# A change to a kernel

A Trainium2 kernel in raw Bass. Each change is traced through the code before it is run; then its result is given, and at the end why.

## The inputs

From the reference program:

~~~python
kernel_name = 'mk_decoder_preln_d4_seqx_r8_54ed21'
~~~

The reference program's inputs, by name, type and shape:

~~~text
x: float32 [4, 256, 256]
ctx_2048: float32 [4, 256, 256]
L0_attn_Wq: float32 [256, 512]
L0_attn_Wk: float32 [256, 256]
L0_attn_Wv: float32 [256, 256]
L0_attn_Wo: float32 [512, 256]
L0_ffn_up_kernel: float32 [256, 1024]
L0_ffn_up_bias: float32 [1024]
L0_ffn_down_kernel: float32 [1024, 256]
L0_ffn_down_bias: float32 [256]
L1_attn_ln1_g: float32 [256]
L1_attn_ln1_b: float32 [256]
L1_attn_ln2_g: float32 [256]
L1_attn_ln2_b: float32 [256]
L1_attn_tm_w: float32 [256]
L1_attn_tm_u: float32 [256]
L1_attn_tm_mu_r: float32 [256]
L1_attn_tm_mu_k: float32 [256]
L1_attn_tm_mu_v: float32 [256]
L1_attn_tm_Wr: float32 [256, 256]
L1_attn_tm_Wk: float32 [256, 256]
L1_attn_tm_Wv: float32 [256, 256]
L1_attn_tm_Wout: float32 [256, 256]
L1_attn_cm_mu_r: float32 [256]
L1_attn_cm_mu_k: float32 [256]
L1_attn_cm_Wr: float32 [256, 256]
L1_attn_cm_Wk: float32 [256, 256]
L1_attn_cm_Wv: float32 [256, 256]
L1_xattn_gamma: float32 []
L1_ffn_down_w: float32 [256, 128]
L1_ffn_down_b: float32 [128]
L1_ffn_up_w: float32 [128, 256]
L1_ffn_up_b: float32 [256]
L1_ffn_router_w: float32 [256, 8]
L1_ffn_router_b: float32 [8]
L1_ffn_shared_w1: float32 [128, 128]
L1_ffn_shared_b1: float32 [128]
L1_ffn_shared_w2: float32 [128, 128]
L1_ffn_shared_b2: float32 [128]
L1_ffn_core_w: float32 [256, 256]
L1_ffn_core_b: float32 [256]
L1_ffn_e0_w1: float32 [128, 128]
L1_ffn_e0_b1: float32 [128]
L1_ffn_e0_w2: float32 [128, 128]
L1_ffn_e0_b2: float32 [128]
L1_ffn_e1_w1: float32 [128, 256]
L1_ffn_e1_b1: float32 [256]
L1_ffn_e1_w2: float32 [256, 128]
L1_ffn_e1_b2: float32 [128]
L1_ffn_e2_w1: float32 [128, 384]
L1_ffn_e2_b1: float32 [384]
L1_ffn_e2_w2: float32 [384, 128]
L1_ffn_e2_b2: float32 [128]
L1_ffn_e3_w1: float32 [128, 512]
L1_ffn_e3_b1: float32 [512]
L1_ffn_e3_w2: float32 [512, 128]
L1_ffn_e3_b2: float32 [128]
L1_ffn_e4_w1: float32 [128, 128]
L1_ffn_e4_b1: float32 [128]
L1_ffn_e4_w2: float32 [128, 128]
L1_ffn_e4_b2: float32 [128]
L1_ffn_e5_w1: float32 [128, 256]
L1_ffn_e5_b1: float32 [256]
L1_ffn_e5_w2: float32 [256, 128]
L1_ffn_e5_b2: float32 [128]
L1_ffn_e6_w1: float32 [128, 384]
L1_ffn_e6_b1: float32 [384]
L1_ffn_e6_w2: float32 [384, 128]
L1_ffn_e6_b2: float32 [128]
L1_ffn_e7_w1: float32 [128, 512]
L1_ffn_e7_b1: float32 [512]
L1_ffn_e7_w2: float32 [512, 128]
L1_ffn_e7_b2: float32 [128]
L2_attn_wq: float32 [256, 256]
L2_attn_wk: float32 [256, 64]
L2_attn_wv: float32 [256, 64]
L2_attn_wo: float32 [256, 256]
L2_ffn_router_w: float32 [16, 256]
L2_ffn_w_gate: float32 [16, 256, 176]
L2_ffn_w_up: float32 [16, 256, 176]
L2_ffn_w_down: float32 [16, 176, 256]
L2_ffn_sh_gate: float32 [256, 704]
L2_ffn_sh_up: float32 [256, 704]
L2_ffn_sh_down: float32 [704, 256]
L2_ffn_sh_gate_w: float32 [256, 1]
L3_attn_wq: float32 [256, 256]
L3_attn_wk: float32 [256, 64]
L3_attn_wv: float32 [256, 64]
L3_attn_wo: float32 [256, 256]
L3_xattn_w: float32 [256]
L3_xattn_u: float32 [256]
L3_ffn_W_up: float32 [1024, 256]
L3_ffn_W_gate: float32 [1024, 256]
L3_ffn_W_down: float32 [256, 1024]
~~~

## The kernel

This version passes the check below. Parts that the changes do not touch are left out, as marked.

~~~python
from contextlib import ExitStack
import numpy as np
import concourse.bass as bass
from concourse import mybir
F32 = mybir.dt.float32
BF16 = mybir.dt.bfloat16
U32 = mybir.dt.uint32
ALU = mybir.AluOpType
ACT = mybir.ActivationFunctionType
AX = mybir.AxisListType.X
P = 128
B, T, D = 4, 256, 256
# ... lines 13 to 47 left out
    at, n = {}, 0
    for name, size in sizes.items():
        at[name] = (n, size)
# ... lines 51 to 62 left out
HEADS = {8: (0, 2, 1, 3), 16: (0, 1), 32: (0,)}
# ... lines 64 to 69 left out
C_AT, C_N = columns(C_SIZES)
def shape_constants():
    c = np.zeros((P, C_N), np.float32)
    def put(name, a):
        at, n = C_AT[name]
# ... lines 75 to 79 left out
    for hd, paired in ((32, False), (8, True), (16, False)):
# ... lines 81 to 88 left out
        cols = np.zeros((P, r, 32))
# ... lines 90 to 110 left out
def build_decoder(nc, x, ctx, wa, wb, wl, w2s, w2u, w2d, vec, rowv, const, out):
# ... lines 112 to 120 left out
    CXT = sb("CXT", [P, KD, B * T])
# ... lines 122 to 124 left out
    CST = sb("CST", [P, C_N])
    identb = sb("identb", [P, P], BF16)
# ... lines 127 to 129 left out
    PS = es.enter_context(nc.psum_tensor("PS", [P, 8, 512], F32))
# ... lines 131 to 133 left out
    def part(store, at, name, k=None):
# ... lines 135 to 143 left out
    cst = lambda name, k=None: part(CST, C_AT, name, k)
    ident = cst("ident")
    def tok(a):
        return a.rearrange("b (h p) d -> p (b h) d", p=P)
    names = ["x_in0", "x_in1", "ctx_in", "ident_in", "const_in", "a_in", "kernels_in", "b_in", "late_in", "ctx_copied",
             "abs_sums", "abs_total",
             "stats", "moments", "std", "rstd", "normed", "turned", "ht",
             "q_largest", "q_powers", "q_scaled", "q_signed", "q_steps", "q_summed", "q_kept", "q_turned", "q_copied",
# ... lines 152 to 155 left out
             "at_scores", "at_max", "at_parts", "at_turned", "at_shift", "at_shifted", "at_exp", "at_masked", "at_values", "at_pv", "at_copied",
             "at_inv", "at_out", "at_added",
             "cap_scores", "cap_tanh", "cap_exp", "cap_masked", "cap_pv", "cap_copied", "cap_inv", "cap_wide", "cap_scaled", "cap_out", "cap_added",
             "maxima", "gaps", "excess", "keep_exp", "key_exp", "new_exp", "old_exp", "key_values", "totals", "old_sums",
             "new_values", "old_values", "denominators", "numerators", "inverse", "quotients",
             "mx_ready", "mx_summed", "mx_std", "mx_rstd", "mx_normed", "mx_based", "mx_turned", "mx_padded", "mx_diff", "mx_mixed", "mx_r", "mx_k",
             "mx_v", "mx_sig", "mx_gated", "mx_vals", "mx_out", "mx_kept", "mx_ck", "mx_cr", "mx_relu", "mx_squared", "mx_gate", "mx_cv",
             "part_first", "part_rest", "part_second", "part_third", "pr_first", "pr_rest", "pr_second", "pr_third",
             "out_done"] + [f"w_slot{j}" for j in range(RING2)] + [f"out_slot{j}" for j in range(RINGE)] + [f"x_slot{j}" for j in range(RINGX)]
    S = {n: sem(n) for n in names}
# ... lines 166 to 172 stand in the diff
        OVER[f"weights{j}"] = (f"gates_back{j}", 16)
    OVER["ups_in"] = (f"gates_back{RINGW}", 16)
    for name, (before, ended) in OVER.items():
        S[name] = S[before]
# ... lines 177 to 181 left out
    def loads(sp):
# ... lines 183 to 185 left out
        last = A_AT["wr"][0]
# ... lines 187 to 195 left out
        sp.dma_start(ROW[:], rowv.to_broadcast([P, R_N])).then_inc(S["b_in"], 16)
# ... lines 197 to 209 left out
    def norm_steps(st, src, dst, dstT=None, first=False, rows=None, pre=None, copies=None, parts=None, tbank=None, begun=True):
        tag = str(nc.next_id())
        tmp = lambda name, shape: st.enter_context(nc.sbuf_tensor(name + tag, shape, F32))
# ... lines 213 to 218 left out
        turned = lambda g: PS[:, tbank(g), :].rearrange("p (k n) -> p k n", k=KD)
# ... lines 220 to 249 left out
        def apply(dve, g):
            dve.wait_ge(S["std"], d["std"] + g + 1)
            dve.reciprocal(rstd[:, two(g)], std[:, two(g)]).then_inc(S["rstd"], 1)
# ... lines 253 to 256 left out
        def rest_of(dve, g):
            dve.wait_ge(S["part_first"], d["part_first"] + g + 1)
            dve.tensor_tensor(left(g), turned(g), split(0, g), ALU.subtract).then_inc(S["part_rest"], 1)
# ... lines 260 to 272 left out
        def root(act, g):
# ... lines 274 to 276 left out
            act.activation(std[:, two(g)], mom[:, two(g), 1], ACT.Sqrt, bias=cst("eps")).then_inc(S["std"], 1)
        def copy(act, g):
            act.wait_ge(S["turned"], d["turned"] + g + 1)
            if parts is None:
                act.activation(left(g), turned(g), ACT.Copy).then_inc(S["ht"], 1)
            else:
                act.activation(split(0, g), turned(g), ACT.Copy).then_inc(S["part_first"], 1)
# ... lines 284 to 296 left out
        def product(pe, g):
            lhs, rhs, nk = rows
            for t in (2 * g, 2 * g + 1):
                for k in range(nk):
                    last = pe.matmul(PS[:, 4 + g, t % 2 * D:(t % 2 + 1) * D], lhs(k, t), rhs(k), start=k == 0, stop=k == nk - 1)
                last.then_inc(S["o_proj"], 1)
        def turn(pe, g):
# ... lines 304 to 310 left out
            last.then_inc(S["turned"], 1)
# ... lines 312 to 329 left out
    def capped_attention(QT, KT, V, wo, scale, softcap, after):
        UNITS = 4
        NQ = B * UNITS
# ... lines 333 to 335 left out
        with ExitStack() as st:
            def tmp(name, shape, dt=F32):
                return st.enter_context(nc.sbuf_tensor(name + tag, shape, dt))
            PT = tmp("PT", [P, 6, 2, 512])
# ... lines 340 to 344 left out
            values = lambda g: PS[:, 4 + g % 2, 0:T]
            sums = lambda b: PS[:, 6 + b % 2, 0:T]
            outs = lambda b: PS[:, (7, 6, 6, 7)[b], :].rearrange("p (t n) -> p t n", t=2)
            with nc.Block() as block:
                @block.tensor
                def _(pe):
                    def score(p):
# ... lines 352 to 354 left out
                        for n in range(2):
                            for h in range(2):
# ... lines 357 to 359 left out
                                last = pe.matmul(scores(p)[:, h, n * T:n * T + T - n * P], k, q, start=True, stop=True,
                                                 skip_group_check=True, tile_position=(at, 0))
                        last.then_inc(S["cap_scores"], 1)
                    def product(g):
                        b, u = quad(g)
                        pe.wait_ge(S["cap_masked"], d["cap_masked"] + 2 * g + 2)
                        if g >= 2:
                            pe.wait_ge(S["cap_copied"], d["cap_copied"] + g - 1)
                        if u == 0 and b >= 2:
                            pe.wait_ge(S["cap_inv"], d["cap_inv"] + b - 1)
                        if u == 0 and b == 3:
                            pe.wait_ge(S["cap_added"], 1)
                        for what in range(2):
                            for n in range(2):
                                for s in range(4):
                                    at = 32 * s
                                    src = PT[:, (2 * g + s // 2) % 6, s % 2, n * T:n * T + T - n * P]
                                    if what == 0:
                                        lhs = V[:, 2 * b + n, (u // 2) * P + at:(u // 2) * P + at + 32]
                                        last = pe.matmul(values(g)[at:at + 32, n * P:T], lhs, src, start=n == 0, stop=n == 1,
                                                         skip_group_check=True, tile_position=(0, at))
                                    else:
                                        last = pe.matmul(sums(b)[at:at + 32, n * P:T], ones8[:, u, :], src,
                                                         start=u == 0 and n == 0, stop=u == UNITS - 1 and n == 1,
                                                         skip_group_check=True, tile_position=(0, at))
                        last.then_inc(S["cap_pv"], 1)
                    def out_product(b):
                        pe.wait_ge(S["cap_scaled"], d["cap_scaled"] + UNITS * (b + 1))
# ... lines 388 to 410 left out
                def _(act):
                    def tanh(p):
# ... lines 413 to 415 left out
                        act.activation(PT[:, p % 6, :, 0:384], scores(p), ACT.Tanh, scale=scale / softcap).then_inc(S["cap_tanh"], 1)
# ... lines 417 to 445 left out
                def _(dve):
# ... lines 447 to 453 left out
                    for g in range(NQ):
                        b, u = quad(g)
                        dve.wait_ge(S["cap_pv"], d["cap_pv"] + g + 1)
                        dve.tensor_copy(QT[:, u, b * T:(b + 1) * T], values(g)).then_inc(S["cap_copied"], 1)
                        if u == UNITS - 1:
                            dve.reciprocal(RD[:, b % 2], sums(b)).then_inc(S["cap_inv"], 1)
                            dve.wait_ge(S["cap_inv"], d["cap_inv"] + b + 1)
                            if b:
                                dve.wait_ge(S["cap_scaled"], d["cap_scaled"] + UNITS * b)
                            for v in range(UNITS):
                                dve.stream_shuffle(RB[:, v, :], RD[:, b % 2], [8 * v] * 32).then_inc(S["cap_wide"], 1)
                        if g >= 10 and g % UNITS == 2:
                            add(g // UNITS - 2)
                    add(B - 2)
                    add(B - 1)
            for name, k in (("cap_scores", NPAIR), ("cap_tanh", NPAIR), ("cap_exp", NPAIR), ("cap_masked", NPAIR),
                            ("cap_pv", NQ), ("cap_copied", NQ), ("cap_inv", B), ("cap_wide", NQ), ("cap_scaled", NQ)):
                done[name] += k
    def shifted_attention(hd, causal, scale, queries, keys, values, output, gamma=None, norm=None, ready=None, prepare=None,
                          loads=None, after=None):
        order = HEADS[hd]
        r = len(order)
        UNITS = 2 * B
        NQ = UNITS * r
        W = 384 if causal else 512
        spans = [(0, T), (P if causal else 0, T)]
        d = dict(done)
        tag = str(nc.next_id())
        with ExitStack() as st:
            def tmp(name, shape, dt=F32):
                return st.enter_context(nc.sbuf_tensor(name + tag, shape, dt))
            PT = tmp("PT", [P, 3, 4, 512])
            MX = tmp("MX", [P, 2, 2, P], BF16 if r == 1 else F32)
            OD = tmp("OD", [P, 2, 2 * T])
            if r == 1:
                M4, R4, S4 = (tmp(x, [P, 2, 2, 4]) for x in ("MA", "MB", "MC"))
# ... lines 490 to 501 stand in the diff
            setup = 1 + (1 if r == 1 else 0) + (2 if causal else 0)
            done["dve_chain"] += setup
            st_bank = lambda g, k: 4 + (4 * g + k) % 3
            st_slot = lambda k: (2, 3, 0, 1)[k]
            with nc.Block() as block:
# ... lines 507 to 511 left out
                def _(pe):
                    def score(g, half):
                        U, v = place(g)
                        if ready is not None and v == 0 and half == 0:
                            ready(pe, U)
                        if g:
# ... lines 518 to 524 stand in the diff
                            n = P * (m + 1) if causal else T
                            for s in slots[half]:
                                steps.append((m, s, n))
                        return U, v, steps
                    def score_step(g, U, v, m, s, n):
                        rows = slice(32 * s, 32 * s + 32)
                        return pe.matmul(PS[:, s, m * T:m * T + n], queries(U, v)[rows, m * P:(m + 1) * P],
                                         keys(U, v)[rows, 0:n], start=True, stop=True, skip_group_check=True,
                                         tile_position=(32 * s, 0))
                    def shifted_wait(g, half):
                        pair = 2 * g + half
                        if half == 0:
                            pe.wait_ge(S["at_shift"], d["at_shift"] + g + 1)
                        if pair >= 1:
                            pe.wait_ge(S["at_exp"], d["at_exp"] + 2 * pair - 1)
                    def shifted_step(g, half, n, j):
                        U, v = place(g)
# ... lines 542 to 544 left out
                        lo, hi = spans[n]
                        bank = PS[:, st_bank(g, k), n * T:n * T + hi - lo]
                        last = pe.matmul(bank, keys(U, v)[rows, n * P:(n + 1) * P], queries(U, v)[rows, lo:hi], start=n == 0,
                                         stop=r > 1, skip_group_check=True, tile_position=(32 * s, 0))
                        return last
                    def subtract_step(g, half, j):
# ... lines 551 to 553 left out
                        parts = MR[rows, g % 2].rearrange("p (a n) -> p a n", a=1).to_broadcast([32, 2, T])
                        return pe.matmul(PS[:, st_bank(g, k), :].rearrange("p (a n) -> p a n", a=2), onesb[rows], parts,
                                         start=False, stop=True, skip_group_check=True, tile_position=(32 * s, 0))
# ... lines 557 to 573 left out
                        if gt is not None:
                            last_t.then_inc(S["at_shifted"], 1)
                    idle = lambda g: 7 if norm is None or g >= 0 else 4
                    def turn(g):
                        if r == 1:
# ... lines 579 to 596 stand in the diff
                            lo, hi = spans[n]
# ... lines 598 to 609 stand in the diff
                        if what:
                            last.then_inc(S["at_pv"], 1)
                    if norm is not None:
                        warm(pe, 0, 24)
                    for g in range(-2, NQ + 1):
# ... lines 615 to 629 stand in the diff
                    if after is not None:
                        for b in range(B):
                            pe.wait_ge(S["at_out"], d["at_out"] + 2 * (b + 1))
                            after["product"](pe, b)
                @block.vector
                def _(dve):
                    dve.memset(MX[:], 0.0).then_inc(S["dve_chain"], 1)
                    if r == 1:
                        dve.memset(onesb[:], 1.0).then_inc(S["dve_chain"], 1)
                    if causal:
                        dve.memset(TRI[:, 0:P], 0.0).then_inc(S["dve_chain"], 1)
                        dve.tensor_scalar(TRI[:, P:T], cst("tril"), -1.0, -NEG, ALU.add, ALU.mult).then_inc(S["dve_chain"], 1)
# ... lines 642 to 645 left out
                    def maxima(g, half):
                        dve.wait_ge(S["at_scores"], d["at_scores"] + 2 * g + half + 1)
                        ps = PS[:, 2 * half:2 * half + 2, :]
                        if causal:
                            for s in slots[half]:
                                for m in range(2):
                                    at = 32 * s + spare(g)
                                    last = dve.tensor_tensor_reduce(
                                        junk[:, s, m * P:m * T + P], PS[:, s, m * T:m * T + (m + 1) * P], TRI[:, (1 - m) * P:T], 1.0, NEG,
                                        ALU.add, ALU.max, MX[:, g % 2, m, at:at + 1])
                            last.then_inc(S["at_max"], 1)
                            return
                        if r == 1:
                            mx = M4[:, g % 2].rearrange("p m s -> p s m")[:, 2 * half:2 * half + 2, :]
                        else:
                            mx = MX[:, g % 2].rearrange("p m (s c) -> p s m c", s=4)[:, 2 * half:2 * half + 2, :, spare(g)]
                        dve.tensor_reduce(mx, ps.rearrange("p s (m n) -> p s m n", m=2), AX, ALU.max).then_inc(S["at_max"], 1)
                    def parts(g):
                        col = lambda c: MX[:, g % 2].rearrange("p m (s c) -> p m s c", s=4)[:, :, :, c]
# ... lines 665 to 670 left out
                        for n, step in enumerate(steps):
                            if n:
                                dve.wait_ge(S["at_parts"], d["at_parts"] + 5 * g + n)
                            step().then_inc(S["at_parts"], 1)
                    def shift(g):
                        U, v = place(g)
                        dve.wait_ge(S["at_turned"], d["at_turned"] + g + 1)
                        if r == 1:
                            if g >= 2:
                                dve.wait_ge(S["at_shifted"], d["at_shifted"] + 2 * g - 2)
# ... lines 681 to 696 stand in the diff
                                norm["apply"](dve, 2)
                            if norm is not None and g == -1:
                                norm["apply"](dve, 3)
                            if r == 1:
# ... lines 701 to 707 left out
                def _(act):
                    def exp(g, k):
                        i = 4 * g + k
                        act.wait_ge(S["at_shifted"], d["at_shifted"] + 2 * g + k // 2 + 1)
                        if g >= 3:
                            act.wait_ge(S["at_pv"], d["at_pv"] + g - 2)
                        act.activation(PT[:, g % 3, st_slot(k), 0:W], PS[:, st_bank(g, k), 0:W], ACT.Exp, scale=scale
                                       ).then_inc(S["at_exp"], 1)
                    def copy(U):
                        act.wait_ge(S["at_pv"], d["at_pv"] + r * (U + 1))
                        if U >= 2:
                            act.wait_ge(S["at_out"], d["at_out"] + U - 1)
                        if gamma is None:
                            act.activation(OD[:, U % 2], PS[:, 7, :], ACT.Copy).then_inc(S["at_copied"], 1)
                        else:
                            act.activation(OD[:, U % 2, 0:T], PS[:, 7, 0:T], ACT.Copy, scale=gamma)
                            act.activation(OD[:, U % 2, T:2 * T], PS[:, 7, T:2 * T], ACT.Copy).then_inc(S["at_copied"], 1)
                    if norm is not None:
                        norm["scalar"](act, MEASURED)
                    for g in range(NQ + 1):
                        if g < NQ:
# ... lines 729 to 734 left out
                            after["root"](act, b)
                @block.gpsimd
                def _(pool):
                    def stage_values(U):
# ... lines 739 to 765 stand in the diff
                        stage_values(0)
                        stage_values(1)
                    for g in range(NQ + 3):
                        if r > 1 and g >= 2 and (g - 2) % r == r - 1 and (g - 2) // r + 2 < UNITS:
                            stage_values((g - 2) // r + 2)
# ... lines 771 to 783 stand in the diff
        sin = cst(f"sin{hd}", 1)
        nchunk = CH // T
        CTX = TT // 2
        BUF = 4
# ... lines 788 to 790 left out
        with ExitStack() as st:
            tag = str(nc.next_id())
            def tmp(name, shape, dt=F32):
                return st.enter_context(nc.sbuf_tensor(name + tag, shape, dt))
# ... lines 795 to 800 left out
            def context_turn(pe, g):
                if g == 0:
                    pe.wait_ge(S["ctx_in"], 16)
                else:
                    pe.wait_ge(S["q_copied"], 2 * g)
                for k in range(KD):
                    for i in range(2):
                        last = pe.transpose(PS[:, 5, k * T + i * P:k * T + (i + 1) * P],
                                            CX[:, 2 * g + i, k * P:(k + 1) * P], ident)
                last.then_inc(S["turned"], 1)
            def context_copy(act, g):
                act.wait_ge(S["turned"], d["turned"] + g + 1)
                act.activation(CXT[:, :, g * T:(g + 1) * T], PS[:, 5, :].rearrange("p (k n) -> p k n", k=KD),
                               ACT.Copy).then_inc(S["ctx_copied"], 1)
            with nc.Block() as block:
# ... lines 816 to 819 left out
                def _(pe):
# ... lines 821 to 849 left out
                    pe.wait_ge(S["ctx_copied"], CTX)
# ... lines 851 to 867 left out
                def _(pool):
                    pool.wait_ge(S["const_in"], 16)
                    for n, (_, dst, j, c) in enumerate(work):
# ... lines 871 to 876 left out
                        pool.tensor_tensor(dst[:, j, c * CH:(c + 1) * CH], RC[:, n % BUF], RS[:, n % BUF], ALU.add).then_inc(S["rope_sum"], 1)
# ... lines 878 to 899 left out
    def project_paired(w, hd, V, spread, arrived=None, **norm_of):
# ... lines 901 to 985 left out
    def grouped_attention(layer, w, hd, scale, arrived=None, turned=False, copies=None, **norm_of):
# ... lines 987 to 990 left out
        with ExitStack() as s2:
            V = H
# ... lines 993 to 1001 left out
            shifted_attention(hd, True, scale,
                              queries=lambda U, v: QM[:, v, U % 2, span(U)],
                              keys=lambda U, v: KS[:, v % 2, U % 2, span(U)],
                              values=lambda U, n: V[:, U // 2 * 2 + n, U % 2 * P:(U % 2 + 1) * P],
                              output=lambda U: (QT[:, U % 2, span(U)], False), after=later)
        return st, later
    def self_attention(layer, w, nq, hd, scale, softcap, arrived, beside):
# ... lines 1009 to 1011 left out
        V = st.enter_context(nc.sbuf_tensor(f"V{layer}", [P, TT, D], F32))
        project(w, nq, hd, QT, KT, V, beside, arrived, first=masks)
# ... lines 1014 to 1016 left out
    def cross_attention(hd, gamma=None, norm=None, loads=None):
        shifted_attention(hd, False, float(hd) ** -0.5,
                          queries=lambda U, v: H[:, U, :], keys=lambda U, v: CX[:, U, :],
                          values=lambda U, n: CXT[:, n, U * P:(U + 1) * P],
# ... lines 1021 to 1024 left out
    def quantise_fp4():
# ... lines 1026 to 1028 left out
        order = (0, 1, 2, 3, 4, 6, 5, 7)
# ... lines 1030 to 1035 left out
        at = {}
# ... lines 1037 to 1043 left out
        def largest(dve, m):
            if m == 0:
                dve.wait_ge(S["kernels_in"], 16)
            dve.tensor_reduce(per(0, m), grp(piece(order[m])), AX, ALU.max, apply_absolute_value=True).then_inc(S["q_largest"], 1)
        def powers(dve):
# ... lines 1049 to 1056 left out
            dve.reciprocal(c, b).then_inc(S["q_powers"], 1)
# ... lines 1058 to 1070 left out
        def steps_of(dve, m):
# ... lines 1072 to 1074 left out
            for j, (middle, rise) in enumerate(STEPS):
                dve.tensor_scalar(at["steps"][:, m % 2, j, :], at["sizes"][:, m], middle, rise, ALU.is_ge, ALU.mult).then_inc(S["q_steps"], 1)
        def summed(pe, m):
            if m >= 2:
                pe.wait_ge(S["q_kept"], m - 1)
            pe.wait_ge(S["q_steps"], len(STEPS) * (m + 1))
# ... lines 1081 to 1090 left out
        def turned_over(pe, i, bank):
            g = TURNS[i]
            pe.wait_ge(S["q_kept"], NEED[i] + 1)
            if i in (0, 2, 4):
                pe.wait_ge(S["ctx_copied"], i // 2 + 1)
            if i in (1, 3, 5):
                pe.wait_ge(S["q_copied"], i)
            for j in range(4):
# ... lines 1099 to 1104 left out
                last = pe.matmul(PS[:, bank, j * P:(j + 1) * P], rounded(m)[:, at0:at0 + P], identb[:], start=True, stop=True,
                                 skip_group_check=True)
            last.then_inc(S["q_turned"], 1)
        def copied(act, i, bank):
            g = TURNS[i]
            act.wait_ge(S["q_turned"], i + 1)
            if g < 4:
                dst, src = up0[:, g // 2, 4 * (g % 2) * P:(4 * (g % 2) + 4) * P], PS[:, bank, :]
            else:
                dst, src = dn0[:, 2 * (g - 4):2 * (g - 4) + 2, :], PS[:, bank, :].rearrange("p (f n) -> p f n", f=2)
            act.activation(dst, src, ACT.Copy).then_inc(S["q_copied"], 1)
# ... lines 1116 to 1136 left out
    def mlp(n, up, down, bias, **norm_of):
        tag = str(nc.next_id())
        with ExitStack() as st:
            def tmp(name, shape, dt=F32):
                return st.enter_context(nc.sbuf_tensor(name + tag, shape, dt))
# ... lines 1142 to 1146 left out
            with nc.Block() as block:
                @block.tensor
                def _(pe):
# ... lines 1150 to 1159 left out
                    def go_down(i, c):
                        pe.wait_ge(S["pr_third"], d["pr_third"] + NCH * i + c + 1)
                        for q in range(TPC):
                            t = c * TPC + q
                            for j in range(3):
                                last = pe.matmul(PS[:, 4 + t // 2, (t % 2) * D:(t % 2 + 1) * D], AP_[:, j, c, q * P:(q + 1) * P],
                                                 down(i), start=i == 0 and t % 2 == 0 and j == 0, stop=i == n - 1 and j == 2,
                                                 skip_group_check=True)
# ... lines 1168 to 1221 left out
    def mixing():
# ... lines 1223 to 1225 left out
        with ExitStack() as st:
            def tmp(name, shape, dt=F32):
                return st.enter_context(nc.sbuf_tensor(name + tag, shape, dt))
# ... lines 1229 to 1240 left out
            cols = lambda g: slice(g * T, (g + 1) * T)
# ... lines 1242 to 1246 left out
            with nc.Block() as block:
                @block.vector
                def _(dve):
# ... lines 1250 to 1260 left out
                    def norm_twice(g):
                        dve.wait_ge(S["mx_std"], 2 * g + 2)
                        dve.reciprocal(rstd[:, 0:2, two(g)], std[:, 0:2, two(g)]).then_inc(S["mx_rstd"], 1)
# ... lines 1264 to 1279 left out
                    def gate_values(g):
                        dve.wait_ge(S["mx_sig"], 3 * (g + 1))
                        r = RR[:, :, cols(g)]
                        dve.tensor_tensor(r, r, EK[:, :, cols(g)], ALU.mult).then_inc(S["mx_gated"], 1)
# ... lines 1284 to 1289 left out
                    def norm_out(g):
                        dve.wait_ge(S["mx_std"], 2 * B + g + 1)
                        dve.reciprocal(rstd[:, 2, two(g)], std[:, 2, two(g)]).then_inc(S["mx_rstd"], 1)
# ... lines 1293 to 1337 left out
                def _(pe):
# ... lines 1339 to 1345 left out
                    def product(g, n, w, bank):
                        for j in range(KD):
                            for k in range(KD):
                                last = pe.matmul(PS[:, bank, j * T:(j + 1) * T], w[:, k, j * P:(j + 1) * P], XM[:, n, k, g, :],
                                                 start=k == 0, stop=k == KD - 1)
                        return last
# ... lines 1352 to 1491 left out
    def experts1():
        E = E1
# ... lines 1494 to 1499 left out
        with ExitStack() as st:
            def tmp(name, shape, dt=F32):
                return st.enter_context(nc.sbuf_tensor(name + tag, shape, dt))
            G, LG, PRB, RK = (tmp(x, [P, TT, E]) for x in ("G", "LG", "PRB", "RK"))
# ... lines 1504 to 1516 left out
            with nc.Block() as block:
# ... lines 1518 to 1611 left out
                def _(dve):
# ... lines 1613 to 1632 left out
                    mine = PRB[:].rearrange("p t (e a) -> p t e a", a=1).to_broadcast([P, TT, E, E])
                    theirs = PRB[:].rearrange("p t (a e) -> p t a e", a=1).to_broadcast([P, TT, E, E])
                    low = cst(f"lower{E}").rearrange("p (a e f) -> p a (e f)", a=1, e=E).to_broadcast([P, TT, E * E])
# ... lines 1636 to 1677 left out
    def experts2(sums, over_partitions, scales, replace):
# ... lines 1679 to 1683 left out
        for name, before in reused.items():
            S[name] = S[before]
            done[name] = done[before]
        with ExitStack() as st:
            def tmp(name, shape, dt=F32):
                return st.enter_context(nc.sbuf_tensor(name + tag, shape, dt))
# ... lines 1690 to 1697 left out
            lower, ones = tmp("lowerb", [P, P], BF16), tmp("onesb", [P, P], BF16)
# ... lines 1699 to 1707 left out
            WU = tmp("WU", [P, E2, W2U])
# ... lines 1709 to 1734 left out
            with nc.Block() as block:
# ... lines 1736 to 1763 left out
                def _(pe):
# ... lines 1765 to 1781 left out
                    def go_down(i, c):
# ... lines 1783 to 1785 left out
                        for j in range(TPC):
                            t = c * TPC + j
                            last = pe.matmul(PS[:, 4 + t // 2, (t % 2) * D:(t % 2 + 1) * D], MO[:, c, j * P:(j + 1) * P],
                                             chunk(i, 2), start=i in (0, FRONT) and t % 2 == 0, stop=i in (FRONT - 1, NSH - 1),
                                             skip_group_check=True)
# ... lines 1791 to 1797 left out
                    def count(pe):
# ... lines 1799 to 1802 left out
                        for t in range(1, TT):
                            pe.matmul(PS[:, 7, t * E2:n], ones[:], m[:, 0:(TT - t) * E2], start=False, stop=t == TT - 1,
                                      skip_group_check=True)
                        for t in range(TT):
                            last = pe.matmul(PS[:, 7, n:n + E2], ones[:], m[:, t * E2:(t + 1) * E2], start=False, stop=t == TT - 1,
                                             skip_group_check=True)
# ... lines 1809 to 1961 left out
                def _(dve):
# ... lines 1963 to 1989 left out
                    dve.tensor_copy(ones[:], cst("ones"))
                    L(dve.memset(PRX[:, :, E2:], -1.0))
                    norm["vector"](dve)
                    PRB = PRX[:, :, 0:E2]
# ... lines 1994 to 2123 left out
    def wkv_scan(left, norm):
        tag = str(nc.next_id())
        with ExitStack() as st:
            def tmp(name, shape, dt=F32):
                return st.enter_context(nc.sbuf_tensor(name + tag, shape, dt))
# ... lines 2129 to 2134 left out
            V = CXT[:].rearrange("p k (b t) -> p k b t", t=T)
# ... lines 2136 to 2285 left out
        at = L_N + RING2 * 3 * D
# ... lines 2287 to 2320 left out
            def tmp(name, shape, dt=F32):
                return st.enter_context(nc.sbuf_tensor(name, shape, dt))
# ... lines 2323 to 2423 left out
        hd = 16
# ... lines 2425 to 2476 left out
        order = [2 * (4 * kb + s) + r for kb in range(2) for r in range(2) for s in range(4)]
        cols = np.concatenate([np.arange(h * hd, (h + 1) * hd) for h in order])
        wq, wo = wq[:, cols], wo[cols]
    else:
        cols = np.concatenate([np.arange(h // group * hd, (h // group + 1) * hd) for h in range(D // hd)])
# ... lines 2482 to 2503 left out
    both = w2s[NSH - 1, :, 0:2 * KD * P].reshape(P, 2, KD, P)
# ... lines 2505 to 2530 left out
~~~

## The check

Each version is built for the chip and then run in the instruction-level simulator with its race detector on. The run must end, and the outputs must be finite and agree with the reference within bounds. A version can fail by a data race, a semaphore race, a deadlock, NaN or inf, wrong values, a read of memory that it has not written, or a refusal by the build. The simulator fills memory that was never written with NaN and refuses most reads of bytes that still belong to an earlier tile.

## Change 1, to the kernel above

~~~diff
--- before.py
+++ after.py
@@ -166,7 +166,7 @@
     done = dict.fromkeys(names, 0)
     OVER = {"rows_kept": ("a_in", 16), "chosen_mask": ("q_largest", 8), "counts": ("q_powers", 4),
             "slots": ("q_scaled", 8), "blocks": ("q_signed", 8), "row_of": ("q_summed", 8), "evacuated": ("q_kept", 8),
-            "blank": ("q_turned", 8)}
+            "blank": ("q_turned", 8), "at_flipped": ("q_steps", 56), "at_sided": ("q_copied", 8), "at_blank": ("ctx_copied", 4)}
     for j in range(RINGE):
         OVER[f"rows{j}"] = (("x_in0", "x_in1", "ident_in", "const_in")[j], 16)
     for j in range(RINGW):
@@ -490,12 +490,22 @@
                 MR = tmp("MR", [P, 2, T], BF16)
                 onesb = tmp("onesb", [P, P], BF16)
             else:
-                VM = tmp("VM", [P, 2, 2, r, P])
+                VM = tmp("VM", [P, 2, 2, r * (P + hd)])
+                RI = tmp("RI", [P, 2, T])
+            SIDE = 288
+            TS = tmp("TS", [P, 2 * SIDE])
+            IV = tmp("IV", [P, T // 32 * r])
             if causal:
                 TRI = tmp("TRI", [P, T])
                 junk = tmp("junk", [P, 4, 384], BF16)
-            turned = PS[:, 2, 0:T] if r > 1 else PS[:, 2, 0:P].bitcast(BF16)
-            ones = cst(f"cols{hd}", r)
+            if causal:
+                turned_at = lambda m: PS[:, 2 + m, P:2 * P]
+                turned = PS[:, 2:4, P:2 * P]
+            else:
+                turned = PS[:, 2, 0:T] if r > 1 else PS[:, 2, 0:P].bitcast(BF16)
+                turned_at = lambda m: turned[:, m * P:(m + 1) * P]
+            ones = cst("cols32", 1)
+            low, high = (cst("qm16")[:, j:j + 1] for j in range(2))
             place = lambda g: (g // r, g % r)
             spare = lambda g: 0 if r == 1 else SPARE[g % 2]
             slots = ((0, 1), (2, 3))
@@ -518,7 +528,8 @@
                             if half == 0:
                                 pe.wait_ge(S["at_max"], d["at_max"] + 2 * g - 1)
                             else:
-                                pe.wait_ge(S["at_shift"], d["at_shift"] + g)
+                                if not causal:
+                                    pe.wait_ge(S["at_shift"], d["at_shift"] + g)
                                 pe.wait_ge(S["at_max"], d["at_max"] + 2 * g)
                         steps = []
                         for m in (1, 0):
@@ -579,18 +590,37 @@
                             pe.wait_ge(S["at_parts"], d["at_parts"] + 5 * g + 5)
                         else:
                             pe.wait_ge(S["at_max"], d["at_max"] + 2 * g + 2)
+                            if causal and g:
+                                pe.wait_ge(S["at_shift"], d["at_shift"] + g)
                         for m in range(2):
-                            last = pe.transpose(turned[:, m * P:(m + 1) * P], MX[:, g % 2, m, :], identb[:] if r == 1 else ident)
+                            last = pe.transpose(turned_at(m), MX[:, g % 2, m, :], identb[:] if r == 1 else ident)
                         last.then_inc(S["at_turned"], 1)
+                    def product_both(g):
+                        U, v = place(g)
+                        h = order[v]
+                        if causal:
+                            pe.wait_ge(S["at_masked"], d["at_masked"] + 2 * g + 2)
+                        else:
+                            pe.wait_ge(S["at_exp"], d["at_exp"] + 4 * g + 4)
+                        if g == 0:
+                            pe.wait_ge(S["at_blank"], d["at_blank"] + 1)
+                        if v == 0:
+                            pe.wait_ge(S["at_values"], d["at_values"] + 2 * U + 2)
+                            if U:
+                                pe.wait_ge(S["at_copied"], d["at_copied"] + U)
+                        side = h * hd // 16 * T
+                        for n in range(2):
+                            lo, hi = spans[n]
+                            for s in range(4):
+                                at = 32 * s
+                                last = pe.matmul(PS[at:at + 32, 7, side + lo:side + hi], VM[:, U % 2, n, h * P + at:h * P + at + 32],
+                                                 PT[:, g % 3, s, n * T:n * T + hi - lo], start=v == 0 and n == 0,
+                                                 stop=v >= r - 2 and n == 1, skip_group_check=True, tile_position=(0, at))
+                        last.then_inc(S["at_pv"], 1)
                     def product(g, what):
                         U, v = place(g)
                         if what == 0:
-                            if causal:
-                                pe.wait_ge(S["at_masked"], d["at_masked"] + 2 * g + 2)
-                            else:
-                                pe.wait_ge(S["at_exp"], d["at_exp"] + 4 * g + 4)
-                            if v == 0 and r > 1:
-                                pe.wait_ge(S["at_values"], d["at_values"] + 2 * U + 2)
+                            pe.wait_ge(S["at_exp"], d["at_exp"] + 4 * g + 4)
                             if v == 0 and U:
                                 pe.wait_ge(S["at_copied"], d["at_copied"] + U)
                         for n in range(2):
@@ -598,12 +628,7 @@
                             for s in range(4):
                                 at = 32 * s
                                 src = PT[:, g % 3, s, n * T:n * T + hi - lo]
-                                if what:
-                                    lhs = ones[:, order[v], :]
-                                elif r == 1:
-                                    lhs = values(U, n)[:, at:at + 32]
-                                else:
-                                    lhs = VM[:, U % 2, n, order[v], at:at + 32]
+                                lhs = ones[:, 0, :] if what else values(U, n)[:, at:at + 32]
                                 last = pe.matmul(PS[at:at + 32, 7, what * T + lo:what * T + hi], lhs, src,
                                                  start=what == 0 and v == 0 and n == 0, stop=v == r - 1 and n == 1,
                                                  skip_group_check=True, tile_position=(0, at))
@@ -615,15 +640,20 @@
                         ahead = g + 2 if g + 2 < NQ else None
                         here = g if 0 <= g < NQ else None
                         both(ahead, here, 0)
+                        if causal and g >= 1:
+                            product_both(g - 1)
                         if 0 <= g + 1 < NQ:
                             if g < 1:
                                 warm(pe, idle(g), 4)
                             turn(g + 1)
-                        if g >= 1:
+                        if r == 1 and g >= 1:
                             product(g - 1, 0)
+                        if r > 1 and not causal and g >= 1:
+                            product_both(g - 1)
                         both(ahead, here, 1)
                         if g >= 1:
-                            product(g - 1, 1)
+                            if r == 1:
+                                product(g - 1, 1)
                         else:
                             warm(pe, idle(g), 8 if g < -1 else 4)
                     warm(pe, 0, 20 if after is None else 4)
@@ -681,16 +711,35 @@
                             dve.tensor_copy(MR[:, g % 2], turned).then_inc(S["at_shift"], 1)
                         else:
                             q = queries(U, v)
+                            if causal:
+                                q = q.rearrange("p (m n) -> p m n", m=2)
                             dve.tensor_tensor(q, turned, q, ALU.add).then_inc(S["at_shift"], 1)
                     def invert(U):
                         dve.wait_ge(S["at_copied"], d["at_copied"] + U + 1)
-                        o = OD[:, U % 2, T:2 * T]
-                        dve.reciprocal(o, o).then_inc(S["at_inv"], 1)
+                        iv = IV[:].rearrange("p (x o) -> p x o", o=1).to_broadcast([P, T // 32 * r, hd])
+                        if r == 1:
+                            o = OD[:, U % 2, T:2 * T]
+                            dve.transpose(TS[:, 0:T], o).then_inc(S["at_flipped"], 1)
+                            sums, inverse = TS[:, 0:T].rearrange("p (j c) -> p j c", c=32)[:, :, 0], IV[:]
+                        else:
+                            o = RI[:, U % 2]
+                            dve.transpose(TS[:].rearrange("p (a x) -> p a x", a=2)[:, :, 0:T],
+                                          OD[:, U % 2].rearrange("p (a n) -> p a n", a=2)).then_inc(S["at_flipped"], 1)
+                            sums = TS[:, 16:16 + 2 * (SIDE - 16)].rearrange("p (a x) -> p a x", a=2)[:, :, 0:T].rearrange(
+                                "p a (j c) -> p a j c", c=32)[:, :, :, 0:16:hd]
+                            inverse = IV[:].rearrange("p (j a k) -> p a j k", a=2, k=r // 2)
+                        dve.wait_ge(S["at_flipped"], d["at_flipped"] + 2 * U + 1)
+                        dve.reciprocal(inverse, sums).then_inc(S["at_flipped"], 1)
+                        dve.wait_ge(S["at_flipped"], d["at_flipped"] + 2 * U + 2)
+                        dve.transpose(o, iv).then_inc(S["at_inv"], 1)
                     for g in range(-2, NQ + 2):
+                        if causal and g + 2 < NQ:
+                            maxima(g + 2, 0)
                         if 0 <= g + 1 < NQ:
                             shift(g + 1)
                         if g + 2 < NQ:
-                            maxima(g + 2, 0)
+                            if not causal:
+                                maxima(g + 2, 0)
                             maxima(g + 2, 1)
                             if norm is not None and g == -2:
                                 norm["measure"](dve, 3)
@@ -739,27 +788,48 @@
                         if U >= 2:
                             pool.wait_ge(S["at_pv"], d["at_pv"] + r * (U - 1))
                         for n in range(2):
-                            pool.tensor_tensor(
-                                VM[:, U % 2, n].rearrange("p r (s c) -> p r s c", s=4),
-                                values(U, n).rearrange("p (a s c) -> p a s c", a=1, s=4).to_broadcast([P, r, 4, 32]),
-                                ones.rearrange("p r (a c) -> p r a c", a=1).to_broadcast([P, r, 4, 32]),
-                                ALU.mult).then_inc(S["at_values"], 1)
+                            pool.tensor_copy(
+                                VM[:, U % 2, n].rearrange("p (h x) -> p h x", h=r)[:, :, 0:P].rearrange(
+                                    "p h (s c) -> p h s c", s=4)[:, :, :, 0:hd],
+                                values(U, n).rearrange("p (s h c) -> p h s c", s=4, h=r)).then_inc(S["at_values"], 1)
+                    def blank():
+                        every = VM[:].rearrange("p u n x -> p (u n) x")
+                        for h in range(r):
+                            mine = every[:, :, h * P:(h + 1) * P]
+                            if hd < 16:
+                                empty = (h + 1) % 2 * hd
+                                pool.memset(mine.rearrange("p w (x c) -> p w x c", c=16)[:, :, :, empty:empty + hd], 0.0)
+                            at = h * hd ^ 16
+                            last = pool.memset(mine.rearrange("p w (s c) -> p w s c", c=32)[:, :, :, at:at + hd], 1.0)
+                        last.then_inc(S["at_blank"], 1)
                     def mask(g, half):
                         pool.wait_ge(S["at_exp"], d["at_exp"] + 4 * g + 2 * half + 2)
                         s = st_slot(2 * half)
                         v = PT[:, g % 3, s:s + 2].rearrange("p s (a n) -> p (s a) n", n=P)[:, 0:8:2, :]
                         pool.affine_select(v, v, [[0, 4], [1, P]], ALU.is_ge, 0.0, base=0,
                                            channel_multiplier=-1).then_inc(S["at_masked"], 1)
+                    def joined(U):
+                        pool.wait_ge(S["at_flipped"], d["at_flipped"] + 2 * U + 1)
+                        a, b = OD[:, U % 2, 0:T], OD[:, U % 2, T:2 * T]
+                        pool.tensor_scalar(a, a, low, None, ALU.mult).then_inc(S["at_sided"], 1)
+                        pool.tensor_scalar(b, b, high, None, ALU.mult).then_inc(S["at_sided"], 1)
+                        pool.wait_ge(S["at_sided"], d["at_sided"] + 3 * U + 2)
+                        pool.tensor_tensor(a, a, b, ALU.add).then_inc(S["at_sided"], 1)
                     def scaled(U):
                         pool.wait_ge(S["at_inv"], d["at_inv"] + U + 1)
                         dst, add = output(U)
-                        o = OD[:, U % 2]
+                        o, by = OD[:, U % 2, 0:T], OD[:, U % 2, T:2 * T]
+                        if r > 1:
+                            pool.wait_ge(S["at_sided"], d["at_sided"] + 3 * U + 3)
+                            by = RI[:, U % 2]
                         if not add:
-                            pool.tensor_tensor(dst, o[:, 0:T], o[:, T:2 * T], ALU.mult).then_inc(S["at_out"], 1)
+                            pool.tensor_tensor(dst, o, by, ALU.mult).then_inc(S["at_out"], 1)
                             return
-                        pool.tensor_tensor(o[:, 0:T], o[:, 0:T], o[:, T:2 * T], ALU.mult).then_inc(S["at_added"], 1)
+                        pool.tensor_tensor(o, o, by, ALU.mult).then_inc(S["at_added"], 1)
                         pool.wait_ge(S["at_added"], d["at_added"] + U + 1)
-                        pool.tensor_tensor(dst, dst, o[:, 0:T], ALU.add).then_inc(S["at_out"], 1)
+                        pool.tensor_tensor(dst, dst, o, ALU.add).then_inc(S["at_out"], 1)
+                    if r > 1:
+                        blank()
                     if prepare is not None:
                         prepare(pool)
                     if r > 1:
@@ -771,13 +841,16 @@
                         if g < NQ and causal:
                             mask(g, 0)
                             mask(g, 1)
+                        if r > 1 and g >= 2 and (g - 2) % r == r - 1:
+                            joined((g - 2) // r)
                         if g >= 3 and (g - 3) % r == r - 1:
                             scaled((g - 3) // r)
             for name, k in (("at_scores", 2 * NQ), ("at_max", 2 * NQ), ("at_turned", NQ), ("at_shift", NQ),
                             ("at_shifted", 2 * NQ), ("at_exp", 4 * NQ), ("at_masked", 2 * NQ if causal else 0),
                             ("at_values", 2 * UNITS if r > 1 else 0), ("at_pv", NQ), ("at_copied", UNITS), ("at_inv", UNITS),
                             ("at_out", UNITS), ("at_added", 0 if output(0)[1] is False else UNITS),
-                            ("at_parts", 5 * NQ if r == 1 else 0)):
+                            ("at_parts", 5 * NQ if r == 1 else 0), ("at_flipped", 2 * UNITS), ("at_blank", 1 if r > 1 else 0),
+                            ("at_sided", 3 * UNITS if r > 1 else 0)):
                 done[name] += k
     def project(w, nq, hd, QT, KT, V, kernels, arrived, first):
         cos = cst(f"cos{hd}", 1)
~~~

### Trace

1. Hunks in order.
   - OVER gains `at_flipped` over `q_steps` (56), `at_sided` over `q_copied` (8) and `at_blank` over `ctx_copied` (4).
   - VM is resized. RI, TS and IV are new. `turned` moves to banks 2 and 3, columns 128:256, when causal. `ones` is redefined, and `low` and `high` are new.
   - score(half 1) drops the `at_shift` wait when causal.
   - turn gains an `at_shift` wait. `product_both` on bank 7 is new, and `product` is left for r=1.
   - The PE loop is reordered.
   - DVE: `shift` gets a 3-D view, `invert` goes through transposes, and maxima(g+2,0) moves before shift(g+1).
   - Pool: `stage_values` becomes a copy, `blank` and `joined` are new, and `scaled` reads RI.
   - The `done` counts are extended.

2. VM layout, hd=16, r=2.
   - The row is 2*(128+16)=288. The copy puts head h, slot s at h*144+32s = h*128+32s+16h.
   - `at = h * hd ^ 16` gives 16 for h=0 and 0 for h=1, so ones fill the other 16 columns.
   - For hd=8, h=1: values are at 8:16, zeros at 0:8 and 16:24, and ones at 24:32.
   - The last slot ends at 128+96+32=256, inside 288. Every column that PE reads has a writer, and PE waits on `at_blank` and `at_values`.

3. Bank 7 accumulation.
   - `side = h * hd // 16 * T`: for hd=16 the sides are 0 and 256. For hd=8 in order 0,2,1,3 they are 0,256,0,256.
   - Only v=0,n=0 has start. By the Trainium skill's PSUM page this clears the bits of the whole bank in the written quadrant, so the first write on side 256 overwrites.
   - n=0 spans 0:T, so every column is first written in full. `stop=v >= r - 2` lands on the last head of each side. The sums are right.

4. Does `invert` read the right columns?
   - After 32x32 block transposes, TS column 32j+c holds row c of the block.
   - Side 0 has its sums in rows 16 and up. The view starts at column 16, at 16+32j, last at 240.
   - Side 1 starts at 16+272=288, rows 0 and up. That matches `SIDE`, and the gap 256:288 is not selected.
   - IV is ordered (j,a,k), i.e. j*r+head. Broadcast by hd it has 8*r*hd=256 columns, and the second transpose puts head h on rows h*hd.
   - Each RAW has an `at_flipped` wait: +2U+1, then +2U+2. The values hold.

5. Buffer reuse.
   - `invert(U)` waits on `at_copied` U+1, and copy(U) waits on `at_out` U-1, so RI[U%2] is free.
   - `joined(U)` waits on the first flip of U before changing OD, so the DVE read precedes it.
   - joined increments `at_sided` three times. `3*U+2` and `3*U+3` match, and done adds 3*UNITS.
   - Flips add 2*UNITS and blank adds 1. These close.
   - The gamma copy scales only columns 0:T. Cross attention's queries `H[:, U, :]` ignore v, which fits r=1, where that half is still the values.

6. Initial counts.
   - 56 should be len(STEPS)*8 and 8 the number of turned copies. ctx_copied is CTX=TT//2=4 with TT=8.
   - The STEPS line is left out. Blocks separate old waits from new increments where the order is printed. No contradiction appears.

7. Deadlock?
   - joined(U) stands at pool trip rU+r+1, after masks of that trip. copy(U) needs at_pv r(U+1), i.e. masks to rU+r-1, already issued.
   - maxima(G,0) needs score(G,0), which waits only on at_max 2G-1. shift(G-1) then needs turn(G-1), which waits on at_max 2G and at_shift G-1, both earlier on DVE.
   - No cycle.

8. Does moving maxima(G,0) ahead of shift(G-1) overwrite MX?
   - MX[G%2] was read by turn(G-2), and shift(G-2), earlier on DVE, waited for its `at_turned`. Closed.

9. Now `turned` when causal: `PS[:, 2:4, P:2 * P]`. Scores write m=0 at 0:128 and m=1 at 256:512, so the bytes 128:256 are free. Are the banks free?
   - Take g=0, G=2. PE: score(2,0) in banks 0 and 1, then turn(1), which waits on at_max 4 and at_shift 1 (base zero), transposes into banks 2 and 3 and raises at_turned to 2.
   - PE then does `both(ahead, here, 1)`: score(2,1) into `PS[:, s, ...]`, s=2,3, i.e. banks 2 and 3.
   - Its waits: the at_shift wait is under `if not causal`, and at_max ≥ 4 is already met.
   - `shifted_wait(g, 1)` has no at_shift line either. It waits on at_exp ≥ 2*pair-1 only, which concerns shifted banks.

10. DVE side of the same trip: maxima(2,0) on banks 0 and 1, then shift(1): `wait_ge(S["at_turned"], ... + 2)` and `dve.tensor_tensor(q, turned, q, ALU.add)`, which reads banks 2 and 3.
    - Nothing makes score(2,1) wait for shift(1) to end. The next at_shift wait on PE is in the following trip, after these matmuls.
    - In every middle trip turn(G-1) is followed directly by score(G,1). The last such pair is G=NQ-1.
    - The old `pe.wait_ge(S["at_shift"], d["at_shift"] + g)` gave exactly this order.

11. Do disjoint columns excuse it?
    - The Trainium skill's PSUM page says a TensorE write and a VectorE read in one bank and quadrant collide even at different columns, and asks for semaphores by bank and quadrant.
    - The transposes release DVE at the moment PE goes on to the four score matmuls, and every quadrant is read by shift. Overlap is the normal schedule.

12. Space: for r=2 about 512 (VM) + 2048 (RI) + 2304 (TS) + 64 (IV) bytes are added. The total cannot be formed, since the other allocations are left out.
    - The new fp32 DVE transposes are SBUF to SBUF in 32-blocks. The Trainium skill does not give a dtype rule for them.

13. Weighing: the layout, counts and buffer reuse close. The one open access is shift(G-1) reading banks 2 and 3 against score(G,1) writing them, with the ordering wait removed. Bytes do not overlap, so only a bank-level check catches it. The forecast is a data race by PSUM bank conflict, with real doubt as to whether the detector works by bank.

Verdict before the run: it fails with a data race (chance of passing: 45 in 100).

### Result

The version failed with a data race.

~~~text
PsumBankConflict: PSUM bank conflict (core 0): DVE READ(PS) and the earlier PE WRITE(PS) both use PSUM bank 2, partitions 0-31, and nothing orders them: the earlier instruction is PE instruction #2107 and engine DVE is only synchronized with PE instructions through #2104.
Prior Instruction I-5659 :  PE Matmult out=[dt.float32@PS_set+1024:[[4096, 128], [1, 128]]] in=[dt.float32@KS2_set+264192:[[4096, 32], [1, 128]], dt.float32@QM2_set+526336:[[8192, 32], [1, 128]]] start_tensor_calc=True stop_tensor_calc=True tile_size=(32, 128) tile_position=(64, 0) 
Current Instruction I-6798 : DVE TensorTensor wait:S[at_turned]>=17 out=[dt.float32@QM2_set:[[8192, 128], [1, 256]]] in=[dt.float32@PS_set+1152:[[4096, 128], [512, 2], [1, 128]], dt.float32@QM2_set:[[8192, 128], [1, 256]]] op=AluOpType.add  update:S[at_shift]++1
~~~

## Trying a fix

Steps 9 to 11 found this: #2107 is `score(1, 1)` at m=0, s=2; the DVE read at PS_set+1152 is `shift(0)`, ordered only through #2104. PE must wait for `shift(g - 1)` before `score(g, 1)`; every score bank needs that, so the `at_shift` wait returns unconditionally.

~~~diff
--- before.py
+++ after.py
@@ -529,6 +529,5 @@
                                 pe.wait_ge(S["at_max"], d["at_max"] + 2 * g - 1)
                             else:
-                                if not causal:
-                                    pe.wait_ge(S["at_shift"], d["at_shift"] + g)
+                                pe.wait_ge(S["at_shift"], d["at_shift"] + g)
                                 pe.wait_ge(S["at_max"], d["at_max"] + 2 * g)
                         steps = []
~~~

`turn(g - 1)` stands before `score(g, 1)` on PE, and `maxima(g, 0)` needs only `score(g, 0)`, so `shift(g - 1)` can finish and the wait closes no cycle. No count or space changes. The risk lies behind the stop at `shift(0)`: `joined`, the strided `invert` and the mask columns of `qm16` have likely not run yet with four heads per unit. Their printed arithmetic and waits close, so a pass is more likely. Chance of passing: 77 in 100.

The patched version passed the check.

The pass confirms the cause and the wait, and shows that the four-head lines that the forecast doubted now pass; the patched version was not run on a chip. The patch cures the fault and gives up the overlap of `score(g, 1)` with `shift(g - 1)`. "every score bank needs that" is false: `turned = PS[:, 2:4, P:2 * P]` covers banks 2 and 3 alone. Naming `score(1, 1)` and `shift(0)` rests on operand shapes left out.

## Why change 1 failed

The case turns on the rule of bank by quadrant, which the message and the PSUM page that step 11 names both give: disjoint columns of one bank are no protection. Before the change an unconditional `at_shift` wait in `score` kept these accesses apart. Moving `turned` back to bank 2 alone would not help, since slot 2 writes there. By the same page a chip could be harmed too: a TensorE write that meets a VectorE read in one bank and quadrant at the same time raises `PSUM_COLLISION`, and colliding reads mostly return wrong data.

The trace in hindsight. The forecast was right. Steps 9 to 11 decided it: the missing `at_shift` wait, then the bank rule despite disjoint columns. Step 10's "followed directly by score(G,1)" rests on the left-out body of `both`; the message shows no ordering there. Step 6 rests on the left-out `STEPS`, and the order inside `both` that step 7 assumes is also unprinted. Step 7's "waits only on at_max 2G-1" leaves out `ready(pe, U)`, which `score` calls when a caller passes one. Step 13's doubt "whether the detector works by bank" is settled: it does. The patched version keeps the VM layout, `joined`, the transposes in `invert`, the OVER names and the early `maxima(g + 2, 0)`, and its pass bears them out together.

To carry over. When a change moves a PSUM operand to unused columns and drops the wait that guarded it, check each other engine's accesses to the same bank and quadrant, not only to the same bytes.
